# A change to a kernel

A Trainium2 kernel in raw Bass. Each change is traced through the code before it is run; then its result is given, and at the end why.

## The inputs

The reference program's inputs, by name, type and shape:

~~~text
x: float32 [4, 256, 128]
ctx_768: float32 [4, 512, 96]
L0_xattn_Wq: float32 [128, 512]
L0_xattn_Wk: float32 [96, 512]
L0_xattn_Wv: float32 [96, 512]
L0_xattn_Wo: float32 [512, 128]
L0_xattn_bo: float32 [128]
L0_ffn_w1: float32 [128, 512]
L0_ffn_b1: float32 [512]
L0_ffn_w2: float32 [512, 128]
L0_ffn_b2: float32 [128]
L1_xattn_Wq: float32 [128, 128]
L1_xattn_bq: float32 [128]
L1_xattn_Wk: float32 [96, 128]
L1_xattn_bk: float32 [128]
L1_xattn_Wv: float32 [96, 128]
L1_xattn_bv: float32 [128]
L1_xattn_W1: float32 [128, 256]
L1_xattn_b1: float32 [256]
L1_xattn_W2: float32 [256, 128]
L1_xattn_b2: float32 [128]
L1_ffn_Wg: float32 [128, 8]
L1_ffn_W1: float32 [8, 128, 512]
L1_ffn_W2: float32 [8, 512, 128]
L1_ffn_W3: float32 [8, 128, 512]
~~~

## The kernel

This version passes the check below. Parts that the changes do not touch are left out, as marked.

~~~python
from contextlib import ExitStack
import concourse.bass as bass
from concourse import mybir
ALU = mybir.AluOpType
ACT = mybir.ActivationFunctionType
F32 = mybir.dt.float32
F16 = mybir.dt.float16
I32 = mybir.dt.int32
AX_X = mybir.AxisListType.X
P = 128
B = 4
S = 256
T = 2
C = 512
CD = 96
KT = C // P
# ... lines 17 to 19 left out
FF = 4
E = 8
# ... lines 22 to 26 left out
SEL0 = 64
SEL1 = 96
VW = DH1 + 1
# ... lines 30 to 35 stand in the diff
        "ident": 3.46, "down0": 0.76, "q1_ln": 5.19, "q1_xn": 5.34, "q1_xT": 1.66, "q1": 9.34, "k1": 2.61,
        "bounce": 9.52, "sT": 0.08, "oT": (4.08, 0.82), "aT": (3.6, 0.93), "y0": (3.23, 1.35), "v0": (4.7, 1.22),
        "k0": (-3.25, 0.76), "q0_ln": -6.62, "q0_xn": -1.88, "q0_xT": -0.3, "q0": (0.99, 0.95), "v1": 0.3,
        "zeros": -0.77, "wipe": -3.06, "init": (1.9, 2.63), "stack": 2.57, "rows": 3.42},
# ... lines 40 to 48 left out
SHIFTED = {
# ... lines 50 to 114 left out
    (7, 'max'): (9.36, 1.6), (7, 'nodes'): 4.83, (7, 'oT'): (0.36, 2.23), (7, 'oT1'): (4.08, 0.44),
    (7, 'place'): 12.22, (7, 'q1'): 12.16, (7, 'q1_ln'): 10.64, (7, 'q1_xT'): 16.15, (7, 'q1_xn'): 1.87,
    (7, 'rank'): 10.22, (7, 'round'): 2.49, (7, 'route'): 19.43, (7, 'rows'): 0.8, (7, 'sT'): 3.64,
# ... lines 118 to 129 stand in the diff
        heads = H0 if it < B else H1
        if place >= heads:
            it, place = it + 1, place - heads
        placed.append((it, place, len(placed), step))
    first = [("init", 0), ("warm", 10), ("ln", "q0", 0), ("split_w", 0), ("cT", 0), ("warm", 6), ("xn", "q0", 0), ("k0", 0, 0), ("warm", 4), ("xT", "q0", 0), ("k0", 0, 1), ("k0", 0, 2), ("k0", 0, 3),
# ... lines 135 to 145 left out
    for it in range(2 * B):
# ... lines 147 to 149 left out
        def step(name, *what, n=0):
            place = SHIFTED.get((it, name), at[name])
# ... lines 152 to 220 left out
        if it == 2 * B - 2:
# ... lines 222 to 226 left out
            for q in range(GROUPS):
                step("gT", "gT", 0, q, n=q)
    order = [what for _, _, _, what in sorted(placed)]
# ... lines 230 to 238 stand in the diff
                ("xT", "q1", b), ("q1", b), ("y1", b), ("ln", "ex", b), ("xn", "ex", b), ("xT", "ex", b), ("logits", b)]
        at = [order.index(what) for what in turn]
        assert at == sorted(at), turn
    return order
# ... lines 243 to 253 left out
def build(nc, t, out):
    ctx = ExitStack()
    with ctx:
        def sb(name, shape, dt=F32):
            return ctx.enter_context(nc.sbuf_tensor(name, shape, dt))
        def sem(name):
            return ctx.enter_context(nc.semaphore(name))
        def sems(name, n):
            return [sem(f"{name}{i}") for i in range(n)]
        ident = sb("ident", [P, P])
        x_sb = sb("x_sb", [P, B * T, P])
        cT = sb("cT", [CD, 2, B * C], F16)
# ... lines 266 to 291 left out
        qS = sb("qS", [P, 2, H1, S], F16)
        kx = sb("kx", [P, 2, M0, C], F16)
        qx = sb("qx", [P, 2, M0, S], F16)
        v0 = sb("v0", [P, 2, KT, H0 * DH0])
        VR = VW * H1 + 32 - VW
        v1 = v0[:, 0, :, :].rearrange("p k n -> p (k n)")[:, 0:2 * KT * VR].rearrange("p (b k n) -> p b k n", b=2, k=KT)
        stage = v0[:, 1, 0:2, :]
        probs = sb("probs", [P, 8, KT * S])
        raw = probs[:, 0:2, :].rearrange("p a b -> p (a b)")[:, 0:B * KT * CD].rearrange("p (c d) -> p c d", d=CD)
        wc_in = probs[0:CD, 2:4, :].rearrange("p a b -> p (a b)")[:, 0:2 * H0 * DH0 + 2 * P]
        xn = sb("xn", [P, 2, T, P])
        xT = sb("xT", [P, 2, S])
        late = kS[:, 0, :, :].rearrange("p h n -> p (h n)").bitcast(F32)
        room = kx[:, :, :, :].rearrange("p s m n -> p (s m n)").bitcast(F32)
        at = [0]
        def part(n, dt=F32):
            n = -(-n * (2 if dt is F16 else 4) // 4)
            at[0] += n
            v = room[:, at[0] - n:at[0]]
            return v if dt is F32 else v.bitcast(dt)
        xe = qx[:, :, :, :].rearrange("p s m n -> p (s m n)").bitcast(F32).rearrange("p (t n) -> p t n", n=P)
# ... lines 313 to 321 left out
        osb = sb("osb", [P, 4, S])
# ... lines 323 to 327 left out
        lg = part(9 * NT * E).rearrange("p (i t e) -> p i t e", i=9, t=NT)
        mask = part(NT * E, F16).rearrange("p (t e) -> p t e", e=E)
        tiles_of = part(4 * E).rearrange("p (i e) -> p i e", e=E)
        turn = part(SLOTS)
# ... lines 332 to 344 stand in the diff
        fixed = [v.rearrange("p (i n) -> p i n", n=FF * S) for v in (
            kS[:, 1, :, :].rearrange("p h n -> p (h n)").bitcast(F32), region[:, 16384:24576].bitcast(F32))]
# ... lines 347 to 364 stand in the diff
        ld_x, ld_c = sems("ld_x", 2), sems("ld_c", 2)
        ld_wk0, ld_w0, ld_wc, ld_w1, ld_w2 = (sem(f"ld_{n}") for n in ("wk0", "w0", "wc", "w1", "w2"))
        wc_hi, wc_split, c_hi = sem("wc_hi"), sem("wc_split"), sem("c_hi")
        ld_stage = sems("ld_stage", 2)
        stage_free = sem("stage_free")
        stack_copied = sem("stack_copied")
        warm_set = sem("warm_set")
        const_pe, zero_kb, stack_init = sem("const_pe"), sem("zero_kb"), sem("stack_init")
        misc_full = sems("misc_full", 4)
        misc_free = sems("misc_free", 4)
        ln_var, ln_rstd, ln_xn = sem("ln_var"), sem("ln_rstd"), sem("ln_xn")
        k_hi, q_hi = sem("k_hi"), sem("q_hi")
        kA_landed, qA_landed = sems("kA_landed", 2), sems("qA_landed", 2)
        kB_landed, qB_landed = sem("kB_landed"), sem("qB_landed")
        kS_landed, qS_landed = sems("kS_landed", 2), sems("qS_landed", 2)
        k_bounced, q_bounced = sem("k_bounced"), sem("q_bounced")
        rows_set = sem("rows_set")
        sc_full, sc_free = sems("sc_full", 2), sems("sc_free", 2)
        sums_set = sem("sums_set")
        av_done, o_free = sem("av_done"), sem("o_free")
        f0b1_set, breaks, nodes, hidden = sem("f0b1_set"), sem("breaks"), sem("nodes"), sem("hidden")
        gate_dif, gate_exp, ex_kept = sem("gate_dif"), sem("gate_exp"), sem("ex_kept")
        mask_set, slots_set, experts_set = sem("mask_set"), sem("slots_set"), sem("experts_set")
        zeroed, sent, taken_hi = sem("zeroed"), sem("sent"), sem("taken_hi")
        ld_taken = sems("ld_taken", GROUPS)
        gu_full, sg_done, hp_done, hT_full, hh_done, hl_done = (sem(n) for n in ("gu_full", "sg_done", "hp_done", "hT_full", "hh_done", "hl_done"))
# ... lines 391 to 405 stand in the diff
                pe.wait_ge(misc_free[bank], use - 1)
            misc[key] = (bank, use)
            return p_misc[:, bank, :], misc_full[bank]
        def misc_wait(eng, key):
            bank, use = misc[key]
            eng.wait_ge(misc_full[bank], use)
            return p_misc[:, bank, :], misc_free[bank]
        def misc_done(eng, key):
            bank, use = misc[key]
            eng.wait_ge(misc_free[bank], use)
# ... lines 416 to 421 left out
        def _(pe):
            def transposes(key, parts):
                ps, full = misc_take(pe, key)
                at = 0
                for src in parts:
                    k, m = src.shape
                    last = pe.transpose(ps[0:m, at:at + k], src, ident[0:k, 0:k])
                    at += k
                last.then_inc(full, 1)
            def context(b):
# ... lines 432 to 436 left out
            def warm(n):
# ... lines 438 to 440 left out
            def keys0(b, m):
# ... lines 442 to 445 left out
                ps, full = misc_take(pe, ("k0", b, m))
                for i, (ws, cs) in enumerate(((0, 0), (1, 0), (0, 1))):
                    last = pe.matmul(ps, wc[:, ws, m * P:(m + 1) * P], cT[:, cs, b * C:(b + 1) * C], start=(i == 0), stop=(i == 2))
                last.then_inc(full, 1)
            def values0(b, kt):
                if b == 0 and kt == 0:
                    pe.wait_ge(wc_split, 2)
                ps, full = misc_take(pe, ("v0", b, kt))
                for i, (cs, ws) in enumerate(((0, 0), (0, 1), (1, 0))):
                    last = pe.matmul(ps, cT[:, cs, b * C + kt * P:b * C + (kt + 1) * P], wc[:, ws, H0 * DH0:2 * H0 * DH0],
                                     start=(i == 0), stop=(i == 2))
                last.then_inc(full, 1)
# ... lines 458 to 464 stand in the diff
                    pe.wait_ge(ld_w0, 16)
                misc_done(pe, ("xT", "q0", b))
                ps, full = misc_take(pe, ("q0", b, i))
# ... lines 468 to 470 left out
                last.then_inc(full, 1)
            def maxima(layer, b, h):
# ... lines 473 to 483 left out
                for i in range(T):
                    ps, full = misc_take(pe, ("max", layer, b, h, i))
                    pe.matmul(ps, q[:, i * P:(i + 1) * P], k, start=True, stop=True).then_inc(full, 1)
            def rows(layer, b, g):
# ... lines 488 to 491 left out
            def scores(layer, b, h):
# ... lines 493 to 593 left out
            def queries1(b):
                n = norms.index(("q1", b))
                misc_done(pe, ("xT", "q1", b))
                ps, full = misc_take(pe, ("q1", b))
# ... lines 598 to 606 left out
            def up1(b):
                misc_done(pe, ("aT1", b))
                ps, full = misc_take(pe, ("h1", b))
                for f in range(2):
                    last = pe.matmul(ps[:, f * S:(f + 1) * S], f1w1[:, f * P:(f + 1) * P], aT[:, 0:S], start=True, stop=True)
                last.then_inc(full, 1)
            def down1(b):
                misc_done(pe, ("h1", b))
                ps, full = misc_take(pe, ("y1", b))
# ... lines 616 to 619 left out
                last.then_inc(full, 1)
            def logits(b):
                n = norms.index(("ex", b))
                misc_done(pe, ("xT", "ex", b))
                ps, full = misc_take(pe, ("logits", b))
                for i in range(T):
                    last = pe.matmul(ps[:, i * E:(i + 1) * E], xT[:, n % 2, i * P:(i + 1) * P], wg[:, :], start=True, stop=True)
                last.then_inc(full, 1)
            def count(half):
                pe.wait_ge(mask_set, half + 1)
                if half == 0:
                    pe.wait_ge(consts_set, 1)
                ps, full = misc_take(pe, ("count", half))
                pe.matmul(ps[:, 0:NT * E], before[:, :], mask[:, :, :].rearrange("p i e -> p (i e)"), start=True, stop=False)
                for i in range(NT - 1):
                    n = NT - 1 - i
                    pe.matmul(ps[:, (i + 1) * E:NT * E], all_ones[:, :], mask[:, i, :].unsqueeze(1).broadcast_to([P, n, E]),
                              start=False, stop=(i == NT - 2))
                for i in range(NT):
                    last = pe.matmul(ps[:, NT * E:NT * E + E], all_ones[:, :], mask[:, i, :], start=(i == 0), stop=(i == NT - 1))
# ... lines 640 to 646 stand in the diff
                    pe.wait_ge(experts_set, half + 1)
                misc_done(pe, ("gT", half, j // 4))
                chosen[k] = pe.value_load(expert_id[0:1, half, j:j + 1], min_val=0, max_val=E - 1)
                if k == 0:
                    pe.wait_ge(stage_free, 3 * E)
                    ring["short"] = True
                    for i in range(2):
                        pe.wait_ge(misc_free[i], ring[i])
# ... lines 655 to 663 left out
            def hidden_t(k):
                pe.wait_ge(hp_done, k + 1)
                if k == 0:
                    pe.wait_ge(o_free, 6 * B)
                if k >= 2:
                    pe.wait_ge(hl_done, k - 1)
# ... lines 670 to 677 stand in the diff
                    pe.matmul(ps[:, 0:2 * P], hh[:, k % 2, 0, f * P:(f + 1) * P], w, start=(f == 0), stop=False)
                for f in range(FF):
                    w = ew2[:, bass.ds(chosen[k], 1), f, 0, :].rearrange("p e n -> p (e n)")
# ... lines 681 to 687 stand in the diff
            for kind, *at in order:
                if kind in steps:
                    steps[kind](*at)
        @block.vector
        def _(dve):
            chain = [0]
            def link(ins):
                chain[0] += 1
                ins.then_inc(dve_chain, 1)
                dve.wait_ge(dve_chain, chain[0])
# ... lines 698 to 708 left out
            def normed(kind, b):
                n = norms.index((kind, b))
                dve.wait_ge(ln_rstd, n + 1)
                if n >= 2:
                    misc_done(dve, ("xT", *norms[n - 2]))
# ... lines 714 to 720 stand in the diff
            def split_w(n):
                cols = slice(0, H0 * DH0) if n == 0 else slice(H0 * DH0, None)
                dve.wait_ge(wc_hi, n + 1)
                dve.tensor_tensor(wc[:, 1, cols], wc_in[:, cols], wc[:, 0, cols], ALU.subtract).then_inc(wc_split, 1)
            def context(b):
                dve.wait_ge(c_hi, b + 1)
                ps, free = misc_wait(dve, ("cT", b))
                cols = slice(b * C, (b + 1) * C)
                dve.tensor_tensor(cT[:, 1, cols], ps[0:CD, :], cT[:, 0, cols], ALU.subtract).then_inc(free, 1)
            def keys0(b, m):
                dve.wait_ge(k_hi, b * M0 + m + 1)
                ps, free = misc_wait(dve, ("k0", b, m))
                dve.tensor_tensor(kx[:, 1, m, :], ps, kx[:, 0, m, :], ALU.subtract).then_inc(free, 1)
            def queries0(b, i):
                dve.wait_ge(q_hi, b * 2 + i + 1)
                ps, free = misc_wait(dve, ("q0", b, i))
                dve.tensor_tensor(qx[:, 1, 2 * i:2 * i + 2, :].rearrange("p m n -> p (m n)"), ps,
                                  qx[:, 0, 2 * i:2 * i + 2, :].rearrange("p m n -> p (m n)"), ALU.subtract).then_inc(free, 1)
            def maxima(layer, b, h):
                for i in range(T):
                    ps, free = misc_wait(dve, ("max", layer, b, h, i))
                    dve.tensor_reduce(mx[:, b % 2, i, h:h + 1], ps, AX_X, ALU.max).then_inc(free, 1)
            def init(n):
# ... lines 744 to 747 left out
            def rows(layer, b, g):
                heads = slice(4 * g, 4 * g + 4)
                dst = qB[SEL0:SEL0 + 4, b % 2, heads, :] if layer == 0 else qS[SEL1:SEL1 + 4, b % 2, heads, :]
                misc_done(dve, ("rows", layer, b, g))
                dve.tensor_copy(dst, mrow[:, :].unsqueeze(1).broadcast_to([4, 4, S])).then_inc(rows_set, 1)
                dve.wait_ge(rows_set, group_number(layer, b, g) + 1)
            def sums_t(b):
                ps, free = misc_wait(dve, ("sT", b))
                dve.reciprocal(rden[:, :, 0:H0], ps.rearrange("p (i h r) -> p i h r", i=T, r=32)[:, :, :, 0]).then_inc(free, 1)
                misc_done(dve, ("sT", b))
            def heads_t(b, i):
                ps, free = misc_wait(dve, ("oT", b, i))
# ... lines 760 to 842 left out
                def wide(v):
                    return v.unsqueeze(2).broadcast_to([P, NT, E])
# ... lines 845 to 853 left out
            def compare(half):
                prob = lg[:, 3, :, :]
                for i in range(NT):
                    this = prob[:, i, :].unsqueeze(2).broadcast_to([P, E, E])
                    other = prob[:, i, :].unsqueeze(1).broadcast_to([P, E, E])
# ... lines 859 to 868 left out
            def best(half):
# ... lines 870 to 876 left out
            def place(half):
                tiles, first, end, part = (tiles_of[:, i, :] for i in range(4))
                pos, slotted, this, other = (lg[:, i, :, :] for i in (6, 7, 8, 1))
                high, both = slot[:, 1, :], slot[:, 2, :]
                def wide(v):
                    return v.unsqueeze(2).broadcast_to([P, NT, E])
                if half == 0:
                    dve.wait_ge(consts_set, 1)
                ps, free = misc_wait(dve, ("count", half))
# ... lines 886 to 889 left out
                dve.scalar_tensor_tensor(pos, first.unsqueeze(1).broadcast_to([P, NT, E]), float(P),
                                         ps[:, 0:NT * E].rearrange("p (i e) -> p i e", i=NT), ALU.mult, ALU.add).then_inc(free, 1)
                misc_done(dve, ("count", half))
                link(dve.scalar_tensor_tensor(slotted, pos, 1.0, mask[:, :, :], ALU.add, ALU.mult))
# ... lines 894 to 910 stand in the diff
                at = slice(4 * q * P, min(4 * q + 4, SLOTS) * P)
                dve.tensor_tensor(takenT[half][:, 1, at], ps[:, 0:at.stop - at.start], takenT[half][:, 0, at], ALU.subtract).then_inc(free, 1)
            def product(k):
# ... lines 914 to 916 left out
                dve.tensor_tensor(hp[:, k % 2, :], sg[:, k % 2, :], p_sc[:, k % 2, :], ALU.mult).then_inc(hp_done, 1)
            def low(k):
                dve.wait_ge(hh_done, k + 1)
                dve.tensor_tensor(hh[:, k % 2, 1, :], p_o[:, k % 2, :], hh[:, k % 2, 0, :], ALU.subtract).then_inc(hl_done, 1)
# ... lines 921 to 927 stand in the diff
                dve.wait_ge(picked[i], 16 * 2 * (half + 1))
                tokens = x_sb[:, half * NT + i, :]
                link(dve.scalar_tensor_tensor(tokens, picks[half][:, 0, i, :], share[:, half, 0, i:i + 1], tokens, ALU.mult, ALU.add))
                dve.scalar_tensor_tensor(tokens, picks[half][:, 1, i, :], share[:, half, 1, i:i + 1], tokens, ALU.mult, ALU.add).then_inc(mixed, 1)
            dve.memset(warm_in.bitcast(F32), 0.0).then_inc(warm_set, 1)
# ... lines 933 to 939 stand in the diff
        @block.scalar
        def _(act):
            def copy_out(dst, key, src=lambda ps: ps):
                ps, free = misc_wait(act, key)
                act.copy(dst, src(ps)).then_inc(free, 1)
            def split_w(n):
# ... lines 946 to 954 left out
            def context(b):
                ps, _free = misc_wait(act, ("cT", b))
                act.copy(cT[:, 0, b * C:(b + 1) * C], ps[0:CD, :]).then_inc(c_hi, 1)
            def keys0(b, m):
                if b and m == 0:
                    stacked(act, b)
                ps, _free = misc_wait(act, ("k0", b, m))
                act.copy(kx[:, 0, m, :], ps).then_inc(k_hi, 1)
            def values0(b, kt):
                copy_out(v0[:, b % 2, kt, :], ("v0", b, kt))
            def xt(kind, b):
                n = norms.index((kind, b))
                copy_out(xT[:, n % 2, :], ("xT", kind, b), lambda ps: ps[:, 0:S])
            def queries0(b, i):
                if b and i == 0:
                    stacked(act, b)
                ps, _free = misc_wait(act, ("q0", b, i))
                act.copy(qx[:, 0, 2 * i:2 * i + 2, :].rearrange("p m n -> p (m n)"), ps).then_inc(q_hi, 1)
            def rows(layer, b, g):
# ... lines 974 to 977 left out
            def softmax(layer, b, h):
# ... lines 979 to 1014 left out
            def keys1(b):
# ... lines 1016 to 1020 left out
                act.activation(kx[:, 0, 0, :], ps, ACT.Identity, bias=bk1[:, 0:1]).then_inc(k_hi, 1)
            def queries1(b):
# ... lines 1023 to 1026 left out
                ps, _free = misc_wait(act, ("q1", b))
                act.activation(qx[:, 0, 0, :], ps[:, 0:S], ACT.Identity, bias=bq1[:, 0:1]).then_inc(q_hi, 1)
            def heads_back1(b):
                copy_out(aT[:, 0:S], ("aT1", b), lambda ps: ps[:, 0:S])
            def up1(b):
                ps, free = misc_wait(act, ("h1", b))
                act.activation(ssb[:, 0, :], ps[:, 0:S], ACT.Relu, bias=f1b1[:, 0:1])
                act.activation(ssb[:, 1, :], ps[:, S:2 * S], ACT.Relu, bias=f1b1[:, 1:2]).then_inc(free, 1)
# ... lines 1035 to 1037 left out
            def taken_t(half, q):
                at = slice(4 * q * P, min(4 * q + 4, SLOTS) * P)
                ps, _free = misc_wait(act, ("gT", half, q))
# ... lines 1041 to 1043 left out
            def gated(k):
# ... lines 1045 to 1049 left out
                act.activation(sg[:, k % 2, :], p_misc[:, k % 2, :], ACT.Silu).then_inc(sg_done, 1)
            def high(k):
                act.wait_ge(hT_full, k + 1)
                if k >= 2:
                    misc_wait(act, ("ym", k - 2))
                act.copy(hh[:, k % 2, 0, :], p_o[:, k % 2, :]).then_inc(hh_done, 1)
            def result(k):
                ps, _free = misc_wait(act, ("ym", k))
# ... lines 1058 to 1064 stand in the diff
                if kind in steps:
                    steps[kind](*at)
        @block.gpsimd
        def _(pool):
            chain = [0]
            def link(ins):
                chain[0] += 1
                ins.then_inc(pool_chain, 1)
                pool.wait_ge(pool_chain, chain[0])
# ... lines 1074 to 1082 left out
            def init(n):
# ... lines 1084 to 1102 left out
            def sums(b, h):
# ... lines 1104 to 1109 left out
                tiles = [probs[:, h % 8, kt * S:(kt + 1) * S] for kt in range(KT)]
                link(pool.tensor_tensor(psums[:, h % 4, :], tiles[0], tiles[1], ALU.add))
                link(pool.tensor_tensor(psums[:, h % 4, :], psums[:, h % 4, :], tiles[2], ALU.add))
                pool.tensor_tensor(psums[:, h % 4, :], psums[:, h % 4, :], tiles[3], ALU.add).then_inc(sums_set, 1)
                pool.wait_ge(sums_set, u + 1)
# ... lines 1115 to 1134 stand in the diff
            def consts():
                pool.wait_ge(k_bounced, 32 * B)
                pool.memset(all_ones[:, :], 1.0)
# ... lines 1138 to 1142 left out
                last.then_inc(consts_set, 1)
            def split(c):
                w, e = (c % 2, c // 2) if c < 2 * E else (2, c - 2 * E)
                pool.wait_ge(ld_stage[c % 2], 16 * (c // 2 + 1))
                if w < 2:
                    high, low, whole = ew[w][:, e, 0, :], ew[w][:, e, 1, :], stage[:, c % 2, :]
                else:
                    high, low, whole = ew2[:, e, :, 0, :], ew2[:, e, :, 1, :], stage[:, c % 2, :].rearrange("p (f n) -> p f n", f=FF)
                link(pool.tensor_copy(high, whole))
                pool.tensor_tensor(low, whole, high, ALU.subtract).then_inc(stage_free, 1)
# ... lines 1153 to 1162 left out
            steps = {"ln": norm, "sum": sums, "init": init, "send": send, "consts": consts, "pick": pick, "split": split}
# ... lines 1164 to 1167 left out
        def _(sp):
# ... lines 1169 to 1181 left out
            sp.dma_start(x_sb[:, T:, :], t["x"][1:B].rearrange("b (i p) d -> p (b i) d", p=P)).then_inc(ld_x[1], 16)
            def stack0(b):
                def part(dst, src, i, low, landed):
                    sp.dma_start(dst[:, b % 2, i::2, :], src[64 * i:64 * i + 64, low, :, :]).then_inc(landed, 16)
# ... lines 1186 to 1200 left out
            def bounce(b):
# ... lines 1202 to 1206 left out
            def stack1(b):
# ... lines 1208 to 1211 left out
                for i in range(2):
                    heads = slice(8 * i, 8 * i + 8)
                    for scr, dst, landed in ((dk, kS, kS_landed), (dq, qS, qS_landed)):
# ... lines 1215 to 1221 stand in the diff
                misc_done(sp, ("z0", 1))
                sp.wait_ge(stack_init, 5)
                sp.dma_start(kS[3 * DH1:P, 1, :, :], kS[3 * DH1:P, 0, :, :]).then_inc(stack_copied, 16)
            experts = [t["L1_ffn_W1"], t["L1_ffn_W3"], t["L1_ffn_W2"].rearrange("e (f p) d -> e p f d", p=P)]
            def stage_in(c):
# ... lines 1227 to 1233 left out
                dst = stage[:, c % 2, :]
                if w == 2:
                    dst = dst.rearrange("p (f d) -> p f d", f=FF)
                sp.dma_start(dst, experts[w][e]).then_inc(ld_stage[c % 2], 16)
            def fetch(half):
                sp.wait_ge(sent, 16 * 2 * NT * (half + 1))
                if half == 0:
                    sp.wait_ge(sc_full[1], head_number(1, B - 1, 0))
                for q in range(GROUPS):
# ... lines 1243 to 1260 stand in the diff
                sp.dma_start(wo0[:, :, :], t["L0_xattn_Wo"].rearrange("(m p) n -> p m n", p=P)).then_inc(ld_w1, 16)
                sp.dma_start(f0w1[:, :], t["L0_ffn_w1"]).then_inc(ld_w1, 16)
# ... lines 1263 to 1266 left out
                for dst, src in ((wq1, "L1_xattn_Wq"), (f1w1, "L1_xattn_W1"),
                                 (wg, "L1_ffn_Wg"), (f1b1, "L1_xattn_b1"), (bq1, "L1_xattn_bq"), (bk1, "L1_xattn_bk")):
                    sp.dma_start(dst[:, :], t[src]).then_inc(ld_w2, 16)
# ... lines 1270 to 1280 stand in the diff
def kernel(**inputs):
    import numpy as _np
# ... lines 1283 to 1301 left out
~~~

## The check

Each version is built for the chip and then run in the instruction-level simulator with its race detector on. The run must end, and the outputs must be finite and agree with the reference within bounds. A version can fail by a data race, a semaphore race, a deadlock, NaN or inf, wrong values, a read of memory that it has not written, or a refusal by the build. The simulator fills memory that was never written with NaN and refuses most reads of bytes that still belong to an earlier tile.

## Change 1, to the kernel above

~~~diff
--- before.py
+++ after.py
@@ -30,6 +30,7 @@
 NT = B * T // 2
 SLOTS = 2 * NT + E - 1
 GROUPS = -(-SLOTS // 4)
+WIDE = P + 4
 PLACES = {
     0: {"max": (1.86, 0.79), "sum": -0.41, "av": (3.3, 0.77), "f_ln": -2.84, "f_xn": -2.17, "f_xT": 4.05,
         "up0": (1.6, 0.1), "round": 7.85, "floor": 1.73, "nodes": -2.0, "slope": 6.04, "interp": 1.03,
@@ -118,12 +119,14 @@
     (7, 'send'): 24.75, (7, 'shares'): 16.74, (7, 'slope'): 9.45, (7, 'split'): (-0.51, 1.6), (7, 'stack'): 4.54,
     (7, 'stage'): (1.81, 1.72), (7, 'up0'): (-2.99, 0.88), (7, 'v1'): 0.87, (7, 'y0'): (-2.38, 1.92),
     (7, 'y1'): 9.74}
+DIRECT = 23
 REST = [(0.12, 'oT1', 3, 0), (0.72, 'oT1', 3, 1), (1.17, 'aT1', 3), (1.4, 'h1', 3), (1.55, 'y1', 3),
         (1.93, 'ln', 'ex', 3), (2.05, 'xn', 'ex', 3), (3.06, 'xT', 'ex', 3), (3.27, 'logits', 3),
         (3.29, 'route', 1), (3.51, 'shares', 1), (3.63, 'compare', 1), (3.68, 'rank', 1), (4.61, 'best', 1),
         (4.79, 'count', 1), (4.84, 'place', 1), (5.44, 'send', 1), (8.85, 'fetch', 1), (13.62, 'gT', 1, 0),
         (13.86, 'gT', 1, 1), (17.72, 'gT', 1, 2), (18.76, 'gT', 1, 3), (19.42, 'pick', 0), (20.61, 'mix', 0, 0),
-        (21.99, 'mix', 0, 1), (26.65, 'mix', 0, 2), (31.47, 'mix', 0, 3)]
+        (21.99, 'mix', 0, 1), (24.65, 'mix', 0, 2), (26.9, 'mix', 0, 3), (0.3, 'iota'), (19.1, 'tags'),
+        (26.7, 'pick', 1), (28.8, 'mix', 1, 0), (30.3, 'mix', 1, 1), (31.8, 'mix', 1, 2), (33.2, 'mix', 1, 3)]
 def schedule():
     placed = []
     def put(it, place, *step):
@@ -230,9 +233,11 @@
     placed = []
     for k in range(2 * SLOTS):
         placed += [(k, ("gu", k)), (k + 1.3, ("hT", k)), (k + 2.6, ("dn", k))]
+        if k >= DIRECT:
+            placed += [(k - 3.8, ("oh", k)), (k + 3.5, ("add", k))]
     placed += [(at, tuple(what)) for at, *what in REST]
     order += [what for at, what in sorted(placed, key=lambda step: step[0])]
-    order += [("pick", 1)] + [("mix", 1, i) for i in range(NT)]
+    order += [("final", i) for i in range(2)]
     for b in range(B):
         turn = [("y0", b, 1), ("ln", "f", b), ("xn", "f", b), ("xT", "f", b), ("up0", b, 0), ("up0", b, 1), ("round", b), ("floor", b),
                 ("nodes", b), ("slope", b), ("interp", b), ("ident", b), ("down0", b), ("ln", "q1", b), ("xn", "q1", b),
@@ -332,13 +337,20 @@
         past = part(SLOTS * E).rearrange("p (t e) -> p t e", e=E)
         expert = part(SLOTS)
         slot = part(3 * NT).rearrange("p (i t) -> p i t", i=3)
-        taken, takenT0 = late[:, 0:SLOTS * P], late[:, SLOTS * P:2 * SLOTS * P].bitcast(F16)
-        taken = taken.rearrange("p (t n) -> p t n", n=P)
+        taken, takenT0 = late[:, 0:SLOTS * WIDE], late[:, SLOTS * WIDE:SLOTS * (WIDE + P)].bitcast(F16)
+        taken = taken.rearrange("p (t n) -> p t n", n=WIDE)
         before = part(P, F16)
         all_ones = part(P, F16)
         expert_id = part(2 * SLOTS).bitcast(I32).rearrange("p (i t) -> p i t", i=2)
         slot_id = part(4 * NT).bitcast(I32).rearrange("p (h s t) -> p h s t", h=2, s=2)
         share = part(4 * NT).rearrange("p (h s t) -> p h s t", h=2, s=2)
+        LATE = 2 * SLOTS - DIRECT
+        late_tiles = slice(SLOTS - LATE, SLOTS)
+        rows1 = part(NT * WIDE).rearrange("p (t n) -> p t n", n=WIDE)
+        iota = part(NT * P, F16)
+        late_slot, late_eq, late_dif, late_share = (part(LATE) for _ in range(4))
+        def expert_rows(i):
+            return xe[:, i, :] if i < NT else rows1[:, i - NT, 0:P]
         gs = sb("gs", [P, 4, NT])
         tri = sb("tri", [P, E, E])
         comb = sb("comb", [P, NT, E])
@@ -347,18 +359,21 @@
         warm_in = qx[:, 0, 0:2, :].rearrange("p m n -> p (m n)")
         psums = sb("psums", [P, 4, S])
         mrow = sb("mrow", [4, S], F16)
+        hot = [v[:, :, :].rearrange("p a n -> p (a n)").bitcast(F16).rearrange("p (i n) -> p i n", n=NT * P)[:, i, :]
+               for v in (psums, osb) for i in range(4)]
         sg = probs[:, 0, :].rearrange("p (a b) -> p a b", a=2)
         hp = probs[:, 1, :].rearrange("p (a b) -> p a b", a=2)
         hh = probs[:, 2, :].bitcast(F16).rearrange("p (b s n) -> p b s n", b=2, s=2)
         y_low = probs[:, 3, 0:2 * P].rearrange("p (b n) -> p b n", b=2)
         y_sb = probs[:, 3, 2 * P:6 * P].rearrange("p (b n) -> p b n", b=4)
+        y_parts = probs[:, 3, 6 * P:8 * P].bitcast(F16).rearrange("p (b s n) -> p b s n", b=2, s=2)
         picks = [probs[:, i, :].rearrange("p (s i n) -> p s i n", s=2, i=NT) for i in (4, 7)]
         takenT = [v.rearrange("p (s n) -> p s n", s=2)
                   for v in (takenT0, probs[:, 5:7, :].rearrange("p i n -> p (i n)")[:, 0:SLOTS * P].bitcast(F16))]
         p_sc = ctx.enter_context(nc.psum_tensor("p_sc", [P, 2, 512], F32))
         p_o = ctx.enter_context(nc.psum_tensor("p_o", [P, 2, 512], F32))
         p_misc = ctx.enter_context(nc.psum_tensor("p_misc", [P, 4, 512], F32))
-        d_in = [nc.dram_tensor(f"slots_in{i}", (SLOTS * P, P), F32).ap() for i in range(2)]
+        d_in = [nc.dram_tensor(f"slots_in{i}", (SLOTS * P, (P, WIDE)[i]), F32).ap() for i in range(2)]
         d_out = [nc.dram_tensor(f"slots_out{i}", (SLOTS * P, P), F32).ap() for i in range(2)]
         dk = nc.dram_tensor("k_scratch", (B, 3, P, C), F16).ap()
         dq = nc.dram_tensor("q_scratch", (B, 3, P, S), F16).ap()
@@ -391,15 +406,16 @@
         y_half, y_set = sem("y_half"), sem("y_set")
         y_kept, picked = sems("y_kept", 4), sems("picked", NT)
         consts_set = sem("consts_set")
+        hot_set, y_high, y_low_set, y_added, added = (sem(n) for n in ("hot_set", "y_high", "y_low_set", "y_added", "added"))
         mixed = sem("mixed")
         dve_chain, pool_chain = sem("dve_chain"), sem("pool_chain")
         stored = sem("stored")
         order = schedule()
         norms = [tuple(at) for kind, *at in order if kind == "ln"]
         misc = {}
-        ring = {"short": False, 0: 0, 1: 0, 2: 0, 3: 0}
+        ring = {"short": False, "direct": False, 0: 0, 1: 0, 2: 0, 3: 0}
         def misc_take(pe, key):
-            bank = len(misc) % 4 if not ring["short"] else 2 + len(misc) % 2
+            bank = len(misc) % 4 if not ring["short"] else 2 + len(misc) % 2 if not ring["direct"] else 2
             ring[bank] += 1
             use = ring[bank]
             if use > 1:
@@ -458,7 +474,7 @@
             def xt(kind, b):
                 n = norms.index((kind, b))
                 pe.wait_ge(ln_xn, n + 1)
-                transposes(("xT", kind, b), [xn[:, n % 2, i, :] if kind != "ex" else xe[:, b * T + i, :] for i in range(T)])
+                transposes(("xT", kind, b), [xn[:, n % 2, i, :] if kind != "ex" else expert_rows(b * T + i) for i in range(T)])
             def queries0(b, i):
                 n = norms.index(("q0", b))
                 if b == 0 and i == 0:
@@ -640,7 +656,7 @@
                 last.then_inc(full, 1)
             def taken_t(half, q):
                 pe.wait_ge(ld_taken[q], 16 * (half + 1))
-                transposes(("gT", half, q), [taken[:, t, :] for t in range(4 * q, min(4 * q + 4, SLOTS))])
+                transposes(("gT", half, q), [taken[:, t, 0:P] for t in range(4 * q, min(4 * q + 4, SLOTS))])
             def gate_up(k):
                 half, j = k // SLOTS, k % SLOTS
                 if j == 0:
@@ -670,8 +686,24 @@
                 for f in range(FF):
                     last = pe.transpose(p_o[:, k % 2, f * P:(f + 1) * P], hp[:, k % 2, f * P:(f + 1) * P], ident[:, :])
                 last.then_inc(hT_full, 1)
+            def numbers():
+                pe.wait_ge(consts_set, 1)
+                ps, full = misc_take(pe, ("iota",))
+                pe.matmul(ps[:, 0:P], all_ones[:, :], before[:, :], start=True, stop=True)
+                pe.matmul(ps[:, P:P + SLOTS], before[:, :], all_ones[:, 0:SLOTS], start=True, stop=True).then_inc(full, 1)
+            def add_direct(k):
+                pe.wait_ge(hot_set, k - DIRECT + 1)
+                pe.wait_ge(y_low_set, k - DIRECT + 1)
+                for i in range(NT):
+                    for s in range(2):
+                        last = pe.matmul(p_misc[:, 3, i * P:(i + 1) * P], hot[k - DIRECT][:, i * P:(i + 1) * P], y_parts[:, k % 2, s, :],
+                                         start=(k == DIRECT and i == s == 0), stop=(k == 2 * SLOTS - 1 and i == NT - 1 and s == 1))
+                last.then_inc(y_added, 1)
             def down(k):
                 pe.wait_ge(hl_done, k + 1)
+                if k == DIRECT:
+                    ring["direct"] = True
+                    pe.wait_ge(misc_free[3], ring[3])
                 ps, full = misc_take(pe, ("ym", k))
                 for f in range(FF):
                     w = ew2[:, bass.ds(chosen[k], 1), f, :, :].rearrange("p e s n -> p (e s n)")
@@ -681,7 +713,7 @@
                     last = pe.matmul(ps[:, 0:P], hh[:, k % 2, 1, f * P:(f + 1) * P], w, start=False, stop=(f == FF - 1))
                 last.then_inc(full, 1)
             chosen = {}
-            steps = {"count": count, "gT": taken_t, "hT": hidden_t, "warm": warm, "cT": context, "k0": keys0, "v0": values0, "xT": xt, "q0": queries0, "max": maxima, "rows": rows, "sc": scores,
+            steps = {"count": count, "iota": numbers, "add": add_direct, "gT": taken_t, "hT": hidden_t, "warm": warm, "cT": context, "k0": keys0, "v0": values0, "xT": xt, "q0": queries0, "max": maxima, "rows": rows, "sc": scores,
                      "av": attend, "sT": sums_t, "oT": heads_t, "aT": heads_back, "y0": project0, "up0": up0, "down0": down0,
                      "k1": keys1, "v1": values1, "q1": queries1, "oT1": heads_t1, "aT1": heads_back1, "h1": up1, "y1": down1,
                      "logits": logits, "gu": gate_up, "dn": down}
@@ -714,7 +746,7 @@
                 if kind == "ex" and b == 0:
                     dve.wait_ge(q_bounced, 32 * B)
                 for i in range(T):
-                    dst = xn[:, n % 2, i, :] if kind != "ex" else xe[:, b * T + i, :]
+                    dst = xn[:, n % 2, i, :] if kind != "ex" else expert_rows(b * T + i)
                     last = dve.tensor_scalar(dst, x_sb[:, b * T + i, :], meanvar[:, n % 2, i, 0:1],
                                              rstd[:, n % 2, i:i + 1], ALU.subtract, ALU.mult)
                 last.then_inc(ln_xn, 1)
@@ -894,17 +926,56 @@
                 dve.tensor_reduce(high, slotted, AX_X, ALU.max)
                 link(dve.tensor_reduce(both, slotted, AX_X, ALU.add))
                 link(dve.tensor_tensor(slot[:, 0, :], both, high, ALU.subtract))
-                dve.tensor_scalar(slot_id[:, half, :, :], slot[:, 0:2, :], 1.0, None, ALU.subtract).then_inc(slots_set, 1)
+                if half == 0:
+                    dve.tensor_scalar(slot_id[:, half, :, :], slot[:, 0:2, :], 1.0, None, ALU.subtract).then_inc(slots_set, 1)
+                else:
+                    dve.tensor_scalar(rows1[:, :, P + 3], slot[:, 0, :], 1.0, None, ALU.subtract)
+                    both_shares(half, slotted, high, this, other)
+                    link(dve.tensor_copy(rows1[:, :, P + 1:P + 3].rearrange("p t s -> p s t"), share[:, half, :, :]))
+                    dve.tensor_scalar(slot_id[:, half, :, :], slot[:, 0:2, :], 1.0, None, ALU.subtract).then_inc(slots_set, 1)
                 link(dve.tensor_tensor(end, first, tiles, ALU.add))
                 link(dve.tensor_tensor(past[:, :, :], turn[:, :].unsqueeze(2).broadcast_to([P, SLOTS, E]),
                                        end.unsqueeze(1).broadcast_to([P, SLOTS, E]), ALU.is_ge))
                 link(dve.tensor_reduce(expert[:, :], past[:, :, :], AX_X, ALU.add))
                 dve.tensor_scalar(expert_id[:, half, :], expert[:, :], E - 1.0, None, ALU.min).then_inc(experts_set, 1)
-                link(dve.tensor_tensor(this, slotted, wide(high), ALU.is_equal))
+                if half == 0:
+                    both_shares(half, slotted, high, this, other)
+            def both_shares(half, slotted, high, this, other):
+                link(dve.tensor_tensor(this, slotted, high.unsqueeze(2).broadcast_to([P, NT, E]), ALU.is_equal))
                 link(dve.tensor_tensor(this, this, comb[:, :, :], ALU.mult))
                 link(dve.tensor_tensor(other, comb[:, :, :], this, ALU.subtract))
                 dve.tensor_reduce(share[:, half, 0, :], other, AX_X, ALU.add)
                 link(dve.tensor_reduce(share[:, half, 1, :], this, AX_X, ALU.add))
+            def numbers():
+                dve.wait_ge(consts_set, 1)
+                ps, free = misc_wait(dve, ("iota",))
+                for i in range(NT):
+                    dve.tensor_scalar(iota[:, i * P:(i + 1) * P], ps[:, 0:P], float(i * P), None, ALU.add)
+                dve.scalar_tensor_tensor(rows1[:, :, P], turn[:, 0:NT], float(P), ps[:, P:P + NT], ALU.mult, ALU.add)
+                dve.scalar_tensor_tensor(late_slot[:, :], turn[:, late_tiles], float(P), ps[:, P:P + LATE], ALU.mult, ALU.add).then_inc(free, 1)
+                misc_done(dve, ("iota",))
+            def tags():
+                for q in range((SLOTS - LATE) // 4, GROUPS):
+                    dve.wait_ge(ld_taken[q], 16 * 2)
+                token, first, second, slot0 = (taken[:, late_tiles, P + i] for i in range(4))
+                dve.tensor_tensor(late_eq[:, :], slot0, late_slot[:, :], ALU.is_equal)
+                link(dve.tensor_tensor(late_dif[:, :], first, second, ALU.subtract))
+                link(dve.tensor_tensor(late_dif[:, :], late_eq[:, :], late_dif[:, :], ALU.mult))
+                link(dve.tensor_tensor(late_share[:, :], second, late_dif[:, :], ALU.add))
+            def one_hot(k):
+                t = k - SLOTS
+                dve.tensor_scalar(hot[k - DIRECT], iota[:, :], taken[:, t, P:P + 1], None, ALU.is_equal).then_inc(hot_set, 1)
+            def add_direct(k):
+                n = k - DIRECT
+                dve.wait_ge(y_high, n + 1)
+                dve.scalar_tensor_tensor(y_parts[:, k % 2, 1, :], y_sb[:, k % 4, :], late_share[:, n:n + 1], y_parts[:, k % 2, 0, :],
+                                         ALU.mult, ALU.subtract).then_inc(y_low_set, 1)
+            def final(i):
+                if i == 0:
+                    dve.wait_ge(y_added, LATE)
+                half_of = slice(NT + 2 * i, NT + 2 * i + 2)
+                dve.tensor_tensor(x_sb[:, half_of, :], x_sb[:, half_of, :],
+                                  p_misc[:, 3, 2 * i * P:2 * (i + 1) * P].rearrange("p (t n) -> p t n", n=P), ALU.add).then_inc(added, 1)
             def taken_t(half, q):
                 dve.wait_ge(taken_hi, half * GROUPS + q + 1)
                 ps, free = misc_wait(dve, ("gT", half, q))
@@ -921,7 +992,7 @@
             def result(k):
                 dve.wait_ge(y_half, k + 1)
                 if k >= 4:
-                    dve.wait_ge(y_kept[k % 4], 16 * (k // 4))
+                    dve.wait_ge(y_kept[k % 4], 16 * min(k // 4, (DIRECT + 3 - k % 4) // 4))
                 ps, free = misc_wait(dve, ("ym", k))
                 dve.tensor_tensor(y_sb[:, k % 4, :], ps[:, 0:P], y_low[:, k % 2, :], ALU.add).then_inc(free, 1)
             def mix(half, i):
@@ -933,7 +1004,7 @@
             steps = {"split_w": split_w, "cT": context, "ln": norm, "xn": normed, "k0": keys0, "q0": queries0, "init": init, "max": maxima, "rows": rows, "sT": sums_t, "oT": heads_t,
                      "y0": project0, "round": rounded, "floor": floor, "slope": slope, "interp": interp, "ident": identity, "down0": add0,
                      "k1": keys1, "v1": values1, "q1": queries1, "oT1": heads_t1, "y1": add1, "logits": logits, "route": route, "shares": shares, "compare": compare, "rank": rank,
-                     "best": best, "place": place, "gT": taken_t, "gu": product, "hT": low, "dn": result, "mix": mix}
+                     "best": best, "place": place, "iota": numbers, "tags": tags, "oh": one_hot, "add": add_direct, "final": final, "gT": taken_t, "gu": product, "hT": low, "dn": result, "mix": mix}
             for kind, *at in order:
                 if kind in steps:
                     steps[kind](*at)
@@ -1058,7 +1129,15 @@
                 if k >= 2:
                     misc_done(act, ("ym", k - 2))
                 act.copy(y_low[:, k % 2, :], ps[:, P:2 * P]).then_inc(y_half, 1)
-            steps = {"split_w": split_w, "cT": context, "k0": keys0, "v0": values0, "xT": xt, "q0": queries0, "rows": rows, "sc": softmax, "av": outputs,
+            def add_direct(k):
+                n = k - DIRECT
+                misc_done(act, ("ym", k))
+                if n == 0:
+                    act.wait_ge(hot_set, 1)
+                if n >= 2:
+                    act.wait_ge(y_added, n - 1)
+                act.activation(y_parts[:, k % 2, 0, :], y_sb[:, k % 4, :], ACT.Identity, scale=late_share[:, n:n + 1]).then_inc(y_high, 1)
+            steps = {"add": add_direct, "split_w": split_w, "cT": context, "k0": keys0, "v0": values0, "xT": xt, "q0": queries0, "rows": rows, "sc": softmax, "av": outputs,
                      "aT": heads_back, "up0": up0, "nodes": nodes_at, "k1": keys1, "q1": queries1, "aT1": heads_back1, "h1": up1,
                      "shares": shares, "gT": taken_t, "gu": gated, "hT": high, "dn": result}
             for kind, *at in order:
@@ -1115,20 +1194,20 @@
             def send(half):
                 pool.wait_ge(slots_set, half + 1)
                 if half == 0:
-                    pool.wait_ge(zeroed, 32)
+                    pool.wait_ge(zeroed, 48)
                 for i in range(NT):
                     if half or i:
                         pool.wait_ge(sent, 16 * 2 * (half * NT + i))
                     for s in range(2):
                         pool.indirect_dma_start(d_in[half], bass.IndirectOffsetOnAxis(ap=slot_id[:, half, s, i:i + 1], axis=0),
-                                                xe[:, half * NT + i, :], None).then_inc(sent, 16)
+                                                xe[:, i, :] if half == 0 else rows1[:, i, :], None).then_inc(sent, 16)
             def pick(half):
-                last = SLOTS * (half + 1)
+                last = (SLOTS, DIRECT)[half]
                 for s in range(4):
                     pool.wait_ge(y_kept[s], 16 * ((last + 3 - s) // 4))
                 for i in range(NT):
-                    if half == 0 and i:
-                        pool.wait_ge(picked[i - 1], 16 * 2)
+                    if i:
+                        pool.wait_ge(picked[i - 1], 16 * 2 * (half + 1))
                     for s in range(2):
                         pool.indirect_dma_start(picks[half][:, s, i, :], None, d_out[half],
                                                 bass.IndirectOffsetOnAxis(ap=slot_id[:, half, s, i:i + 1], axis=0)).then_inc(picked[i], 16)
@@ -1215,7 +1294,7 @@
                         if dst is qS and i == 0:
                             sp.wait_ge(q_bounced, 32 * (b + 1))
                             if b == 1:
-                                sp.wait_ge(zeroed, 32)
+                                sp.wait_ge(zeroed, 48)
                         view = scr[b].rearrange("s (d h) n -> (s d) h n", h=H1)
                         sp.dma_start(dst[0:3 * DH1, b % 2, heads, :], view[:, heads, :]).then_inc(landed[i], 16)
             def zeros():
@@ -1243,18 +1322,29 @@
                     if half == 1:
                         misc_done(sp, ("gT", 0, q))
                     tiles = slice(4 * q, min(4 * q + 4, SLOTS))
-                    sp.dma_start(taken[:, tiles, :], d_in[half].rearrange("(t p) n -> p t n", p=P)[:, tiles, :]).then_inc(ld_taken[q], 16)
+                    sp.dma_start(taken[:, tiles, 0:(P, WIDE)[half]],
+                                 d_in[half].rearrange("(t p) n -> p t n", p=P)[:, tiles, :]).then_inc(ld_taken[q], 16)
             def keep(k):
+                if k >= DIRECT:
+                    return
                 misc_done(sp, ("ym", k))
                 sp.dma_start(d_out[k // SLOTS].rearrange("(t p) n -> p t n", p=P)[:, k % SLOTS, :], y_sb[:, k % 4, :]).then_inc(y_kept[k % 4], 16)
+            def store_pair(i):
+                sp.wait_ge(added, i + 1)
+                half_of = slice(NT + 2 * i, NT + 2 * i + 2)
+                sp.dma_start(out.rearrange("b (i p) d -> p (b i) d", p=P)[:, half_of, :], x_sb[:, half_of, :]).then_inc(stored, 16)
             def store(half, i):
+                if half == 1:
+                    return
                 sp.wait_ge(mixed, half * NT + i + 1)
                 sp.dma_start(out.rearrange("b (i p) d -> p (b i) d", p=P)[:, half * NT + i, :], x_sb[:, half * NT + i, :]).then_inc(stored, 16)
             def wipe():
                 sp.wait_ge(stack_init, 4)
-                for half in range(2):
-                    sp.dma_start(d_in[half].rearrange("(t p) n -> p t n", p=P),
-                                 qS[:, 1, 0:SLOTS, :].bitcast(F32)).then_inc(zeroed, 16)
+                none = qS[:, 1, :, :].rearrange("p h n -> p (h n)").bitcast(F32)
+                for rows, wide in ((d_in[0], P), (d_in[1], WIDE), (d_out[1][(SLOTS - LATE) * P:SLOTS * P], P)):
+                    n = rows.shape[0] // P
+                    sp.dma_start(rows.rearrange("(t p) n -> p t n", p=P),
+                                 none[:, 0:n * wide].rearrange("p (t n) -> p t n", n=wide)).then_inc(zeroed, 16)
             def rest_of_weights(n):
                 if n != 1:
                     return
@@ -1270,11 +1360,11 @@
                 sp.dma_start(f1w2[:, :, :], t["L1_xattn_W2"].rearrange("(m p) n -> p m n", p=P)).then_inc(ld_w2, 16)
                 sp.dma_start(bv1[:, :], row(t["L1_xattn_bv"])).then_inc(ld_w2, 16)
                 sp.dma_start(f1b2[:, :], row(t["L1_xattn_b2"])).then_inc(ld_w2, 16)
-            steps = {"stack0": stack0, "zeros": zeros, "bounce": bounce, "stack1": stack1, "stage": stage_in, "init": rest_of_weights, "wipe": wipe, "fetch": fetch, "dn": keep, "mix": store}
+            steps = {"stack0": stack0, "zeros": zeros, "bounce": bounce, "stack1": stack1, "stage": stage_in, "init": rest_of_weights, "wipe": wipe, "fetch": fetch, "dn": keep, "mix": store, "final": store_pair}
             for kind, *at in order:
                 if kind in steps:
                     steps[kind](*at)
-            sp.wait_ge(stored, 16 * B * T)
+            sp.wait_ge(stored, 16 * (NT + 2))
 _INS = ['x', 'ctx_768', 'L0_xattn_Wq', 'L0_xattn_Wk', 'L0_xattn_Wv', 'L0_xattn_Wo', 'L0_xattn_bo', 'L0_ffn_w1', 'L0_ffn_b1',
         'L0_ffn_w2', 'L0_ffn_b2', 'L1_xattn_Wq', 'L1_xattn_bq', 'L1_xattn_Wk', 'L1_xattn_bk', 'L1_xattn_Wv', 'L1_xattn_bv',
         'L1_xattn_W1', 'L1_xattn_b1', 'L1_xattn_W2', 'L1_xattn_b2', 'L1_ffn_Wg', 'L1_ffn_W1', 'L1_ffn_W2', 'L1_ffn_W3']
~~~

### Trace

1. Hunks, in the diff's order.
 - `WIDE = 132`. `DIRECT = 23`. REST gains `iota`, `tags`, `pick 1` and `mix 1`, and `mix 0 2` and `mix 0 3` move earlier.
 - `schedule` adds `oh` and `add` for k = 23..29, and appends `final`.
 - `taken` is 132 wide; new parts `rows1`, `iota`, `late_*` lie in `room` (kx). `hot` views lie on psums and osb; `y_parts` lies in probs row 3. `d_in[1]` is 132 wide.
 - New semaphores: `hot_set`, `y_high`, `y_low_set`, `y_added`, `added`. `misc_take` gets the bank-2-only mode.
 - PE gains `numbers` and `add_direct` (bank 3).
 - DVE gains `numbers`, `tags`, `one_hot`, `add_direct`, `final`, and a reordered `place`. ACT gains `add_direct`.
 - Pool `send` and `pick`, and SP `fetch`, `keep`, `store`, `store_pair`, `wipe`, change.

2. Sizes. SLOTS = 15, LATE = 7, late tiles 8..14. `late` needs 15·132 + 15·128 = 3900 fp32. The heads `8 * i : 8 * i + 8` for two i give H1 = 16, so it has 16·512/2 = 4096. The printed parts in `room` come to 688 + 528 + 256 + 28 = 1500 of 2048 fp32; unprinted lines may add more. `wipe` reads 1980 of 2048 fp32 of qS. `y_parts` ends exactly at 8P = 1024. These fit as far as printed.

3. Can `rows1` or `iota` overwrite kx while keys still use it? `iota` is written after `consts_set`, and `consts` waits `k_bounced, 32 * B`. `rows1` is first written by `normed("ex", 2)`; `lg`, in the same kx region, is already used by earlier token blocks. The exact earlier wait on DVE is left out; nothing printed breaks it.

4. Values. all_ones.T @ before gives the column number, and before.T @ all_ones gives the partition number, if `before` is the strict triangle. Tokens reach 511, exact in F16. `late_slot` is tile·128 + p. An empty slot holds token 0 and shares 0, so it adds zero. `d_out[1]` rows 1024..1919 are zeroed, so `mix` adds nothing for late slots. The sums are right.

5. Bank 3. `down(23)` waits `misc_free[3], ring[3]`, then takes only bank 2. `add_direct` starts only at k = 23, i = s = 0. As the Trainium skill's PSUM page says, that clears the whole bank's bits and later first writes overwrite. Other column groups therefore accumulate properly, and `final` reads after `y_added` reaches 7.

6. y_sb reuse. For k = 27, `min(6, (26 - 3) // 4)` = 5, matching stores k = 3..19 in slot 3. For k = 24 it is 6 (0..20). The ACT read of k = 23 is covered because DVE waits `y_high` 1 at order 26.5, before result 27 at 29.6. y_parts reuse at n ≥ 2 waits `y_added, n - 1`. `hot` has 8 views and 7 uses, each once. These close.

7. `pick(1)` waits y_kept for last = 23: 6, 6, 6, 5 stores, which is right for k = 0..22. Is `picked[3]` still ordered between halves? In the old order, half 1 waited for result 29 (order 31.6), which followed `mix 0 3` (31.47) on DVE. Now it needs only result 22 (24.6), while `mix 0 3` stands at 26.9. Pool waits `picked[i - 1]`, so in neither half does it wait for `picked[3]` from half 0 before issuing half 1's. DVE's `picked[3] >= 32` could formally be met by half 1's increments. The Trainium skill's DMA page says that DMAs through one queue are not ordered. In time, half 0's gathers are long finished, so this is a possible semaphore race that depends on how the detector treats the queue.

8. The new `final` on DVE. `final(0)` reads and writes x_sb tiles 4, 5; `final(1)` reads and writes 6, 7. The writers are `mix(1, i)`, whose last op is `dve.scalar_tensor_tensor(tokens, ...).then_inc(mixed, 1)`, with no link. Which wait puts that write before the read? `final(0)` has `dve.wait_ge(y_added, LATE)`; `final(1)` has none.

9. By hand, the DVE tail is: `mix 1 2` (31.8), `add 29` (32.5), `mix 1 3` (33.2), `final 0`, `final 1`. y_added = 7 needs y_low_set = 7, which `add 29` raises. That proves `mix 1 0`, `1 1` and `1 2` (tiles 4, 5, 6) finished, since they stand before `add 29`. `mix 1 3` stands after it. Its second op writes tile 7 and increments `mixed`, on which DVE never waits; only `store` waited on `mixed`, and `store` now returns for half 1.

10. Does another line cover tile 7? Inside `mix(1, 3)` the link covers only the first op. `final(0)` waits on a value independent of `mix 1 3`. `final(1)` then reads `x_sb[:, half_of, :]`, tiles 6 and 7, with no wait. The Trainium skill's VectorE page says the DRAIN does not make a same-engine read after write safe without a semaphore; it also says one intervening DVE op removed the stale read in its measurements. `final(0)` is one such op, so values may come out right. Elsewhere this code puts a self-wait on such a dependency: `link(...)` between the two ops of `mix`, `misc_done(dve, ("iota",))` after `numbers`, `rows_set` after `rows`. A detector that requires those finds nothing ordering tile 7.

11. Remaining places. `one_hot` follows `tags`, whose last op is linked. ACT reads `late_share` after `hot_set` 1. `add_direct` on DVE reads y_sb after `y_high`, which follows ACT's `misc_done`. `send(1)` reads rows1 after `slots_set` 2, which comes last in DVE order. `store_pair` waits `added`, and the final total 16·(4 + 2) = 96 matches 4 + 2 stores. No wait cycle appears: pool's `pick(1)` needs nothing later on DVE.

12. Ranking. The unordered read of x_sb tile 7 in `final(1)` after the write in `mix(1, 3)` is there on every schedule, so it stands first. The picked[3] semaphore ordering is second, since it depends on the queue's treatment. The forecast is a data race on x_sb between two DVE instructions.

Verdict before the run: it fails with a data race (chance of passing: 14 in 100).

### Result

The version failed with a data race.

~~~text
RaceCondition: Single-core race (core 0)
READ(x_sb) without proper synchronization with prior op WRITE(x_sb) which is DVE instruction #702, but this READ is only synchronized with DVE instructions through #701.
Prior Instruction I-6663 : DVE TensorScalarPtr wait:S[dve_chain]>=142 out=[dt.float32@x_sb_set+896:[[1024, 128], [1, 128]]] in=[dt.float32@probs_set+8064:[[8192, 128], [1, 128]], dt.float32@kx_set+1199:[[2048, 128], [1, 1]], dt.float32@x_sb_set+896:[[1024, 128], [1, 128]]] op0=AluOpType.mult reverse0=False op1=AluOpType.add reverse1=False apply_transpose=False is_tensor_scalar_addr=False is_scalar_tensor_tensor=True is_tensor_tensor_scan=False negate_second_output=False  update:S[mixed]++1
Current Instruction I-6666 : DVE TensorTensor out=[dt.float32@x_sb_set+768:[[1024, 128], [1, 256]]] in=[dt.float32@x_sb_set+768:[[1024, 128], [1, 256]], dt.float32@p_misc_set+1792:[[2048, 128], [1, 256]]] op=AluOpType.add  update:S[added]++1
~~~

## Trying a fix

Steps 9 and 10 found it: I-6663 (DVE #702) is the second op of `mix(1, 3)`, I-6666 is `final(1)`, synchronized only through #701. A wait on `mixed` must precede the reads. Step 7's `picked[3]` doubt is met too, by a Pool wait.

~~~diff
--- before.py
+++ after.py
@@ -974,4 +974,5 @@
                 if i == 0:
                     dve.wait_ge(y_added, LATE)
+                    dve.wait_ge(mixed, 2 * NT)
                 half_of = slice(NT + 2 * i, NT + 2 * i + 2)
                 dve.tensor_tensor(x_sb[:, half_of, :], x_sb[:, half_of, :],
@@ -1204,4 +1205,6 @@
             def pick(half):
                 last = (SLOTS, DIRECT)[half]
+                if half:
+                    pool.wait_ge(picked[NT - 1], 16 * 2)
                 for s in range(4):
                     pool.wait_ge(y_kept[s], 16 * ((last + 3 - s) // 4))
~~~

`mixed` rises once per `mix`, eight times in all, and every one precedes `final(0)` on DVE, so the count 2 * NT is reached and covers tiles 4 to 7 for both calls. Pool's wait needs only half 0's own gathers, issued earlier, so no cycle arises; it orders half 1's `picked[3]` increments after the counted ones. What remains is `store_pair` and the value comparison, which the race cut off; both look right by hand. Chance of passing: 88 in 100.

The patched version passed the check.

The run confirms the wait on `mixed` and the store and value checks after it; the patched version was not run on a chip. It cures the fault. `final(0)` needs only tiles 4 and 5, so only `final(1)` needs the wait for all eight mixes. The Pool wait was not tested alone: it orders half 1's `picked[3]` increments after half 0's.

## Why change 1 failed

The deciding rule: an earlier DVE write counts as ordered before a later DVE read only through a wait or an explicit drain, and issue order on the engine is neither. Before the change half 1's reader was SP's store, behind `sp.wait_ge(mixed, half * NT + i + 1)`.

Harm on a chip is unclear (not run): `final(0)` stands between the two ops, and one intervening op removed the stale read in the VectorE page's cases.

The trace in hindsight. The forecast of the trace was right, and steps 8 to 10 decided it. Step 2's open sum is nearly settled: the printed parts put `share[:, 1, 1, 3]` at 687 and the message has it at 1199, so left-out parts before it take 512, making 2012 of 2048. Step 7's doubt over `picked[3]` drew no report, though the failing run had already passed `mix(0, 3)` and `mix(1, 3)`; its "long finished" is a guess about timing. The patched version replaces that guess with a wait: before, Pool's printed waits on `picked` stopped at `picked[2]`, and none of its printed waits followed DVE's wait for `picked[3]`. Step 3 rested on a left-out wait.

To carry over. When a change moves the consumer of a result to the engine that produces it, check that between the last write and the read this engine either waits, on the semaphore that the earlier consumer used or on another whose counted increment is ordered after that write, or drains explicitly.
